# A change to a kernel

A Trainium2 kernel in raw Bass. Each change is traced through the code before it is run; then its result is given, and at the end why.

## The inputs

From the reference program:

~~~python
kernel_name = 'mk_cond_resid_d4_seqx_r4_e2dbf8'
~~~

The reference program's inputs, by name, type and shape:

~~~text
x: float32 [64, 64, 512]
itok_B_1_198: int32 [64]
itok_Bx257_0_4111: int32 [64, 257]
itok_B_37_3939: int32 [64]
itok_B_0_15: int32 [64]
itok_B_0_6: int32 [64]
L0_cond_weights: float32 [200, 64, 64]
L1_cond_Wq: float32 [512, 512]
L1_cond_Wk: float32 [256, 512]
L1_cond_Wv: float32 [256, 512]
L1_cond_Wo: float32 [512, 512]
L1_cond_q_norm_scale: float32 [64]
L1_cond_k_norm_scale: float32 [64]
L1_cond_k_blocks: float32 [4112, 4, 16, 64]
L1_cond_v_blocks: float32 [4112, 4, 16, 64]
L2_cond_W: float32 [16, 512, 512]
L2_cond_b: float32 [16, 512]
L3_cond_W: float32 [512, 512]
L3_cond_A: float32 [8, 16, 512]
L3_cond_Bm: float32 [8, 512, 16]
L3_cond_scalings: float32 [8]
~~~

## The kernel

This version passes the check below. Parts that the changes do not touch are left out, as marked.

~~~python
from contextlib import ExitStack
import concourse.bass as bass
from concourse import mybir
F32 = mybir.dt.float32
I32 = mybir.dt.int32
F32R = mybir.dt.float32r
BF16 = mybir.dt.bfloat16
ALU = mybir.AluOpType
ACT = mybir.ActivationFunctionType
AXX = mybir.AxisListType.X
NB, T, D = 64, 64, 512
PAIRS = NB // 2
P = 128
KC = D // P
H, G, HD = 8, 4, 64
GP = G // 2
BLOCK, NBLK, NPOOL = 16, 257, 4112
# ... lines 18 to 22 left out
CH = SPAN // 3
NCH = 3
# ... lines 25 to 33 left out
KVW = 2 * G * HD
# ... lines 35 to 50 left out
def at(tile, per_tile, i):
    return tile * per_tile + (i + 1)
def wait(eng, sem, value):
    if isinstance(value, int) and value <= 0:
        return
    eng.wait_ge(sem, value)
def wait_all(eng, passed, *pairs):
    for sem, value in pairs:
        wait(eng, sem, value)
    eng.sem_inc(passed, 1)
def exact_products(mm, out, pairs, start, stop):
    todo = [(l, r) for lh, ll, rh, rl in pairs for l, r in ((lh, rh), (lh, rl), (ll, rh))]
    for i, (l, r) in enumerate(todo):
        last = mm(out, l, r, start=start and i == 0, stop=stop and i == len(todo) - 1)
    return last
def build(nc, t, out):
    ctx = ExitStack()
    with ctx:
        def sb(name, shape, dt=F32):
            return ctx.enter_context(nc.sbuf_tensor(name, shape, dt))
        def sem(name):
            return ctx.enter_context(nc.semaphore(name))
        bank = [ctx.enter_context(nc.psum_tensor(f"bank{i}", [P, 512], F32)) for i in range(8)]
        x1_d = nc.dram_tensor("x1_scratch", [PAIRS, P, D], F32).ap()
        qt_d = nc.dram_tensor("qt_scratch", [PAIRS, P, D], F32).ap()
        kv_d = nc.dram_tensor("kv_scratch", [NB * T, KVW], F32).ap()
# ... lines 77 to 79 left out
        kvd_v = kv_d.rearrange("(n p) f -> n p f", p=P)
        out_v = out.rearrange("(n p) f -> n p f", p=P)
        w0_v = t["w0"].rearrange("(s c) d -> s c d", c=T)
        w2_v = t["w2"].rearrange("(e p) f -> e p f", p=P)
        b2_v = t["b2"].unsqueeze(1).to_broadcast([E, T, D])
# ... lines 85 to 88 left out
        idxT = sb("idxT", [CH, 2 * NCH, NB], I32)
# ... lines 90 to 92 left out
        KVE = sb("KVE", [CH, 2 * NCH * KVW])
        idxs_e = sb("idxs_e", [CH, 2, 2 * NCH], I32)
        QT = sb("QT", [P, 2, KC, T])
# ... lines 96 to 120 left out
        s_ve = sem("values_out_of_psum")
# ... lines 122 to 126 left out
        s_sum = sem("rotation_summed")
        s_rsum = sem("rotation_half")
        s_ri = sem("norm_ready")
# ... lines 130 to 132 left out
        s_x1 = sem("x1_ready")
        s_xtp = sem("x1_turned")
        s_xt = sem("x1t_ready")
        s_qps = sem("q_done")
        s_kvps = sem("kv_done")
        s_qe = sem("q_copied")
        s_kve = sem("kv_copied")
        s_var = sem("variance_ready")
        s_sd = sem("deviation_ready")
# ... lines 142 to 147 stand in the diff
        s_qto = sem("qt_out")
        s_kvo = sem("kv_out")
        s_reg_e = [sem(f"gather_args{i}") for i in range(2)]
        s_old_e = [sem(f"kv_old{i}") for i in range(2)]
        s_new_e = [sem(f"kv_new{i}") for i in range(2)]
        pa = ExitStack()
        with pa:
            def sa(name, shape, dt=F32):
                return pa.enter_context(nc.sbuf_tensor(name, shape, dt))
            wlr = sa("wlr", [P, NWL])
            wqkv = wlr[:, 0:KC * 1024].rearrange("p (k n) -> p k n", k=KC)
            wqh = sa("wqh", [P, KC, 1024], F32R)
            wql = sa("wql", [P, KC, 1024], F32R)
            bd = sa("bd", [P, P])
            X = sa("X", [P, D])
            X1 = sa("X1", [P, D])
            XTH = sa("XTH", [P, KC, P], F32R)
            XTL = sa("XTL", [P, KC, P], F32R)
            QK = sa("QK", [P, H + G, HD])
            SQ = sa("SQ", [P, H + G, HD])
            RT = sa("RT", [P, H + G, HD])
            SW = sa("SW", [P, H + G, HD])
            KVR = sa("KVR", [P, KVW])
            QR = sa("QR", [P, H, HD])
            ss = sa("ss", [P, H + G])
# ... lines 173 to 178 stand in the diff
            nsc = sa("nsc", [P, 2, HD])
            nscn = sa("nscn", [P, 2, HD])
            kvb = sa("kvb", [P, PAIRS], I32)
            cond = sa("cond", [1, NB], I32)
            pos = sa("pos", [P, PAIRS])
            trig = sa("trig", [P, 5, PAIRS, HD // 2])
            ang, tr, trk = trig[:, 0], trig[:, 1:3], trig[:, 3:5]
# ... lines 186 to 216 left out
            shared = KVE[0:NB, 0:(WSLOTS - 1) * NB * SLOTS // 2].bitcast(BF16)
# ... lines 218 to 223 left out
            none, some = (trig[0:CH, 3 + i, :, :].rearrange("p b c -> p (b c)")[:, 0:NCH * NB] for i in range(2))
# ... lines 225 to 234 left out
            def bodies(eng, body, between={}):
                cuts = sorted({1, PAIRS - 3, PAIRS - 2, PAIRS - 1, PAIRS} | set(between))
                begin = 0
                for cut in cuts:
# ... lines 239 to 244 left out
                    begin = cut + 1
                    if cut in between:
                        between[cut]()
            def has_pair(q):
                return not isinstance(q, int) or 0 <= q < PAIRS
            def in_turn(*parts):
                def run():
# ... lines 252 to 257 stand in the diff
            @block.vector
            def _(dve):
                n = [0]
                def step(ins, name=None):
                    n[0] += 1
                    ins.then_inc(s_prep, 1)
                    if name:
# ... lines 265 to 274 left out
                def angles(a, b):
                    w = b - a
                    x, y, z = ang[:, a:b], tr[:, :, a:b], trk[:, :, a:b]
                    step(v.tensor_tensor(x, pos[:, a:b].unsqueeze(2).to_broadcast([P, w, HD // 2]),
                                         inv[:, :].unsqueeze(1).to_broadcast([P, w, HD // 2]), ALU.mult))
                    yield
                    both(lambda k, turn: v.tensor_scalar(z[:, k], x, 1.0 / (2 * PI), turn, ALU.mult, ALU.add))
                    yield
                    both(lambda k, turn: v.tensor_scalar(z[:, k], z[:, k], MAGIC, MAGIC, ALU.add, ALU.subtract))
                    yield
                    both(lambda k, turn: v.scalar_tensor_tensor(y[:, k], z[:, k], -C1, x, ALU.mult, ALU.add))
                    yield
                    both(lambda k, turn: v.scalar_tensor_tensor(y[:, k], z[:, k], -C2, y[:, k], ALU.mult, ALU.add))
                    yield
                    both(lambda k, turn: v.tensor_scalar(y[:, k], y[:, k], turn * 2 * PI, 3.1415925, ALU.add, ALU.min))
# ... lines 290 to 294 left out
                rest = angles(EARLY, PAIRS)
                def tables(a, b):
                    hh = HD // 2
                    for q in range(2):
                        def w(tile, c):
                            return tile[:, q, c:c + hh].unsqueeze(1).to_broadcast([P, b - a, hh])
                        v.tensor_tensor(tab1[:, q, a:b, 0:hh], trk[:, 1, a:b], w(nsc, 0), ALU.mult)
                        v.tensor_tensor(tab1[:, q, a:b, hh:HD], trk[:, 1, a:b], w(nsc, hh), ALU.mult)
                        v.tensor_tensor(tab2[:, q, a:b, 0:hh], trk[:, 0, a:b], w(nsc, 0), ALU.mult)
                        step(v.tensor_tensor(tab2[:, q, a:b, hh:HD], trk[:, 0, a:b], w(nscn, hh), ALU.mult))
                def indices():
                    dve.wait_ge(s_wq, KC)
                    dve.wait_ge(s_const, N_CONST)
                    for i_, f_, j_, g_ in ((kvi, kvf, ti, slot0), (kri, krf, kr2, kr3)):
                        step(v.tensor_copy(f_[:, :], i_[:, :]))
                        yield
                        step(v.tensor_scalar(j_[:, :], f_[:, :], float(1 - WINDOW), 0.0, ALU.add, ALU.max))
# ... lines 312 to 320 left out
                    step(v.scalar_tensor_tensor(rw[:, :], slotw[:, :], -float(BLOCK), kvf[:, :], ALU.mult, ALU.add))
                    yield
                    step(v.scalar_tensor_tensor(krf[:, :], kr3[:, :], float(BLOCK), krf[:, :], ALU.mult, ALU.subtract))
                    yield
                    step(v.tensor_scalar(moff[:, :], krf[:, :], float(A_MAX), None, ALU.add))
# ... lines 326 to 329 left out
                    step(v.scalar_tensor_tensor(row21[:, :], pmf[0:NB, 0:1], float(RUNS), slot0[:, :],
                                                ALU.mult, ALU.add))
                    yield
                    step(v.scalar_tensor_tensor(row5[:, :], pmf[0:NB, 0:1], float(WRUNS), slotw[:, :],
                                                ALU.mult, ALU.add), "rows")
# ... lines 335 to 348 left out
                    step(v.tensor_scalar(c80[:, :, 0, :], by_slot, pmf[0:NB, 0:1], None, ALU.mult))
                    yield
                    step(v.scalar_tensor_tensor(c80[:, :, 1, :], u80[:, :].rearrange("p (a b) -> p a b", a=WSLOTS),
                                                1.0, by_slot, ALU.add, ALU.mult))
# ... lines 353 to 358 left out
                    for i in range(WSLOTS):
                        step(v.tensor_scalar(ew[:, :], twb[:, :], tab5[:, i:i + 1], None, ALU.is_equal))
                        yield
                        step(v.scalar_tensor_tensor(later[:, i, :], f257[:, :], mxf[:, i:i + 1], ew[:, :],
                                                    ALU.is_lt, ALU.mult), "later")
# ... lines 364 to 371 left out
                    for part in range(2):
                        step(v.scalar_tensor_tensor(uc[:, :, part, 0:BLOCK], beaten, 0.0, c80[:, :, part, :],
                                                    ALU.is_equal, ALU.mult), "uc")
                    yield
                    io = f257[:, 0:BLOCK].unsqueeze(1).to_broadcast([NB, SLOTS, BLOCK])
                    step(v.scalar_tensor_tensor(phys[:, :, :], tab21[:, :].unsqueeze(2).to_broadcast([NB, SLOTS, BLOCK]),
                                                float(BLOCK), io, ALU.mult, ALU.add))
# ... lines 379 to 384 left out
                    lw, old = (bank[k][0:CH, 0:NCH * NB] for k in (5, 6))
                    step(v.tensor_scalar(none, lw, 0.0, BIG, ALU.is_equal, ALU.mult))
                    step(v.tensor_scalar(some, lw, 0.0, BIG, ALU.is_gt, ALU.mult))
                    yield
                    step(v.scalar_tensor_tensor(idxT[:, NCH:2 * NCH, :].rearrange("p c b -> p (c b)"), lw, -1.0, none,
                                                ALU.add, ALU.add))
                    v.tensor_tensor(idxT[:, 0:NCH, :].rearrange("p c b -> p (c b)"), old, some, ALU.add
# ... lines 392 to 399 left out
                    step(v.tensor_scalar(adapt[:, :], adf[:, :], pnf[:, 0:1], scal[:, 0:1], ALU.is_equal, ALU.mult))
                    yield
                def first(q):
                    dve.wait_ge(s_xin, at(q, 16, 15))
                    dve.wait_ge(s_l0, at(q, 1, 0))
                    wait(dve, s_x1o, 16 * q)
                    wait(dve, s_xtp, q)
                    v.tensor_tensor(X1[:, :], bank[0][:, :], X[:, :], ALU.add).then_inc(s_x1, 1)
                def turned(q):
                    dve.wait_ge(s_xth, at(q, 1, 0))
                    v.tensor_tensor(XTL[:, :, :].rearrange("p a b -> p (a b)"), bank[1][:, :],
                                    XTH[:, :, :].rearrange("p a b -> p (a b)").bitcast(F32),
                                    ALU.subtract).then_inc(s_xt, 1)
                R = 5
                def rotated(p, a, b, q, which):
                    dst, tab = ((RT, tab1), (SW, tab2))[which - 1]
                    v.tensor_tensor(dst[:, a:b, :], QK[:, a:b, :],
                                    tab[:, q, bass.ds(p, 1), :].to_broadcast([P, b - a, HD]),
                                    ALU.mult).then_inc(s_rope, 1)
# ... lines 419 to 449 stand in the diff
                                    ALU.mult).then_inc(s_qr, 1)
                def body(p):
                    if is_last(p):
                        return keys_then_queries(p)
                    if has_pair(p):
                        dve.wait_ge(s_qe, at(p, 1, 0))
                        wait(dve, s_sum, p)
                        rotated(p, 0, H, 0, 2)
                        wait(dve, s_qr, p)
                        rotated(p, 0, H, 0, 1)
                    if has_pair(p + 1) and not (isinstance(p, int) and p == 0):
                        turned(p + 1)
                    if not has_pair(p):
                        return
                    dve.wait_ge(s_kve, at(p, 1, 0))
                    rotated(p, H, H + G, 1, 1)
                    rotated(p, H, H + G, 1, 2)
                    v.tensor_reduce(ss[:, :], SQ[:, :, :], AXX, ALU.add).then_inc(s_rope, 1)
                    dve.wait_ge(s_rope, at(p, R, R - 1))
                    v.tensor_scalar(var[:, :], ss[:, :], 1.0 / HD, EPS, ALU.mult, ALU.add).then_inc(s_var, 1)
                    if has_pair(p + 2):
                        first(p + 2)
                    dve.wait_ge(s_sd, at(p, 1, 0))
                    v.reciprocal(ri[:, :], sd[:, :]).then_inc(s_ri, 1)
                def split(high, low, raw):
                    return v.tensor_tensor(low, raw, high.bitcast(F32), ALU.subtract)
                def weight_low(k):
                    dve.wait_ge(s_wqh, k + 1)
                    split(wqh[:, k, :], wql[:, k, :], wqkv[:, k, :]).then_inc(s_wq, 1)
# ... lines 479 to 485 left out
                step(v.tensor_scalar(pos[:, :], kvb[:, :], pmf[:, 0:1], None, ALU.add))
# ... lines 487 to 491 left out
                step(v.tensor_scalar(nsc[:, :, :], nsc[:, :, :], 1.0, None, ALU.add))
                step(v.tensor_scalar(nscn[:, :, :], nsc[:, :, :], -1.0, None, ALU.mult))
# ... lines 494 to 506 left out
                def late_low(i):
                    def run():
                        dve.wait_ge(s_wlh, i + 1)
                        part = slice(i * 1024, (i + 1) * 1024)
                        split(wlh[:, part], wll[:, part], wlr[:, part]).then_inc(s_wl, 1)
                    return run
                between = {p: go_on(1, rest) for p in (0, 1, 2, 4)}
                between.update({3: lambda: tables(EARLY // 2, EARLY), 5: go_on(2, rest),
                                6: in_turn(go_on(1, rest), go_on(5))})
                between.update({7: more_tables(EARLY, 12), 9: more_tables(12, 16), 12: more_tables(16, 20),
                                13: more_tables(20, 24), 14: more_tables(24, 28), 22: more_tables(28, PAIRS)})
# ... lines 518 to 525 stand in the diff
            def _(sp):
                sp.dma_start(cond[:, :], t["cond"].rearrange("(o b) -> o b", o=1)).then_inc(s_cond, 16)
                sp.dma_start(X[:, :], x_v[0]).then_inc(s_xin, 16)
                def blocks(q):
                    numbers = [sp.value_load(cond[0:1, bass.ds(q * 2 + half, 1)], min_val=0, max_val=S0 - 1)
                               for half in range(2)]
                    wait(sp, s_l0, q)
                    for half, number in enumerate(numbers):
                        part = slice(half * T, (half + 1) * T)
                        sp.dma_start(bd[part, part], w0_v[bass.ds(number, 1)]).then_inc(s_bd, 16)
# ... lines 536 to 538 left out
                sp.dma_start(kvb[0:T, :], t["kv2"][0, :].partition_broadcast(T)).then_inc(s_posin, 16)
                sp.dma_start(kvb[T:P, :], t["kv2"][1, :].partition_broadcast(T)).then_inc(s_posin, 16)
                sp.dma_start(inv[:, :], t["inv"].partition_broadcast(P)).then_inc(s_posin, 16)
                for dst, src in (
# ... lines 543 to 548 left out
                ):
                    sp.dma_start(dst, src).then_inc(s_small, 16)
                sp.dma_start(eid[:, :], t["id"].rearrange("(o b) -> o b", o=1)).then_inc(s_wlate, 16)
                blocks(1)
                sp.wait_ge(s_x1, 1)
                sp.dma_start(X[:, :], x_v[1]).then_inc(s_xin, 16)
                sp.dma_start(x1_d[0], X1[:, :]).then_inc(s_x1o, 16)
                def store_qt(q):
                    sp.wait_ge(s_qt, at(q, 1, 0))
                    sp.dma_start(qt_d[bass.ds(q, 1)], QT[:, :, :, :].rearrange("p b c t -> p (b c t)")
                                 ).then_inc(s_qto, 16)
                def body(p):
                    if has_pair(p + 2):
                        blocks(p + 2)
                    if has_pair(p + 1):
                        sp.wait_ge(s_x1, at(p + 1, 1, 0))
# ... lines 565 to 576 stand in the diff
                    sp.dma_start(tabw_d, tab5[:, :]).then_inc(s_tabout, 16)
                def tables_in():
                    sp.wait_ge(s_tabout, 32)
                    sp.dma_start(twb[:, :], tabw_d.rearrange("b s -> (b s)").partition_broadcast(NB)
                                 ).then_inc(s_tabin, 16)
                    sp.dma_start(trb[:, :, :].rearrange("p b s -> p (b s)"),
                                 tab_d.rearrange("b s -> (b s)").partition_broadcast(NB)).then_inc(s_tabin, 16)
                def late_weights(*loads):
                    def run():
                        sp.wait_ge(s_lw, 3)
                        for dst, src in loads:
                            sp.dma_start(dst, src).then_inc(s_wlate, 16)
# ... lines 589 to 597 left out
                store_qt(PAIRS - 1)
                sp.wait_ge(s_x1o, 16 * PAIRS)
                sp.wait_ge(s_kvo, 16 * PAIRS)
            @block.gpsimd
            def _(pool):
# ... lines 603 to 609 left out
                counting(pm[0:T, :], 0, 0, 1)
                counting(pm[T:P, :], 0, 0, 1)
# ... lines 612 to 616 left out
                for tile, step, base, up in ((i257[:, :], 1, 0, 0),
                                             (i80i[:, :], 1, 0, 0), (bco[:, :], 0, 1, T), (mxi[:, :], 1, 0, WSLOTS),
# ... lines 619 to 623 left out
                for h, value in enumerate((float(T), 1.0)):
                    m = shiftf[2 * BLOCK * h:2 * BLOCK * (h + 1), :]
                    make(nc.gpsimd.affine_select(out=m, in_=m, compare_op=ALU.not_equal, fill=value,
                                                 base=(SPER - 1) * BLOCK, pattern=[[-1, SHIFTW]], channel_multiplier=1))
                for j in range(2):
                    m = mask[T * j:T * (j + 1), :]
                    make(nc.gpsimd.affine_select(out=m, in_=m, compare_op=ALU.is_ge, fill=NEG, base=A_MAX,
                                                 pattern=[[-1, MASKW]], channel_multiplier=1))
                    make(nc.gpsimd.affine_select(out=m, in_=m, compare_op=ALU.is_ge, fill=NEG,
                                                 base=WINDOW - 1 - A_MAX, pattern=[[1, MASKW]],
# ... lines 634 to 656 stand in the diff
                def pages():
                    pool.wait_ge(s_prep, PREP["rows"])
                    for out_, table, rows, runs in ((tabi21, "tab21", row21, RUNS), (tabi5, "tab5", row5, WRUNS)):
                        pool.indirect_dma_start(
                            out=out_[:, :], out_offset=None, in_=t[table],
                            in_offset=bass.IndirectOffsetOnAxis(ap=rows[:, 0:1], axis=0),
                            bounds_check=NB * runs - 1, oob_is_err=False).then_inc(s_tabg, 16)
                def first_rows(b, c):
                    def run():
                        if c == 0:
                            pool.wait_ge(s_idx, 1)
                            nc.gpsimd.tensor_copy(idxs_e[:, b, :], idxT[:, :, b:b + 1].rearrange("p a o -> p (a o)")
                                                  ).then_inc(s_reg_e[b], 1)
                            pool.wait_ge(s_reg_e[b], 1)
                        a = (b * NCH + c) * KVW
                        pool.indirect_dma_start(
                            out=KVE[:, a:a + KVW], out_offset=None, in_=t["pool"],
                            in_offset=bass.IndirectOffsetOnAxis(ap=idxs_e[:, b, c:c + 1], axis=0),
                            bounds_check=NPOOL * BLOCK - 1, oob_is_err=False).then_inc(s_old_e[b], 16)
                    return run
                early = {25: first_rows(0, 0), 26: in_turn(first_rows(0, 1), first_rows(0, 2))}
# ... lines 678 to 691 stand in the diff
                    return nc.scalar.activation(dst, src, ACT.Copy)
                def turned(q):
                    act.wait_ge(s_xtp, at(q, 1, 0))
                    wait(act, s_kvps, q)
                    copy(XTH[:, :, :].rearrange("p a b -> p (a b)"), bank[1][:, :]).then_inc(s_xth, 1)
                for k in range(KC):
                    act.dma_start(wqkv[:, k, :], t["wqkv"][k * P:(k + 1) * P, :]).then_inc(s_wqkv[k], 16)
                for k in range(KC):
                    act.wait_ge(s_wqkv[k], 16)
                    copy(wqh[:, k, :], wqkv[:, k, :]).then_inc(s_wqh, 1)
# ... lines 702 to 705 left out
                sines(1, 0, EARLY)
                def late_high(i):
                    def run():
                        act.wait_ge(s_wlate, 16 * 5)
                        part = slice(i * 1024, (i + 1) * 1024)
                        copy(wlh[:, part], wlr[:, part]).then_inc(s_wlh, 1)
                    return run
# ... lines 713 to 724 stand in the diff
                    copy(QK[:, 0:H, :], bq)
                    nc.scalar.activation(SQ[:, 0:H, :], bq, ACT.Square).then_inc(s_qe, 1)
                    act.wait_ge(s_qto, 16 * (p - 1))
                    act.wait_ge(s_qtp, p)
                    copy(QT[:, :, :, :].rearrange("p b c t -> p c b t"),
                         bank[4][:, :].rearrange("p (c b t) -> p c b t", c=KC, b=2)).then_inc(s_qt, 1)
                    act.wait_ge(s_var, p + 2)
                    nc.scalar.activation(sd[:, 0:H], var[:, 0:H], ACT.Sqrt).then_inc(s_sd, 1)
                def body(p):
                    if is_last(p):
                        return keys_then_queries(p)
                    if has_pair(p):
                        act.wait_ge(s_qps, at(p, 1, 0))
                        wait(act, s_rope, 5 * p)
                        copy(QK[:, 0:H, :], bq)
                        nc.scalar.activation(SQ[:, 0:H, :], bq, ACT.Square).then_inc(s_qe, 1)
                        act.wait_ge(s_kvps, at(p, 1, 0))
                        copy(QK[:, H:H + G, :], bk)
                        nc.scalar.activation(SQ[:, H:H + G, :], bk, ACT.Square).then_inc(s_kve, 1)
                    if has_pair(p + 1):
                        turned(p + 1)
                    if has_pair(p - 1):
                        wait(act, s_qto, 16 * (p - 1))
                        act.wait_ge(s_qtp, at(p - 1, 1, 0))
                        copy(QT[:, :, :, :].rearrange("p b c t -> p c b t"),
                             bank[4][:, :].rearrange("p (c b t) -> p c b t", c=KC, b=2)).then_inc(s_qt, 1)
                    if has_pair(p):
                        act.wait_ge(s_var, at(p, 1, 0))
                        nc.scalar.activation(sd[:, :], var[:, :], ACT.Sqrt).then_inc(s_sd, 1)
                        wait(act, s_kvo, 16 * p)
                        copy(KVR[:, G * HD:KVW], bank[3][:, G * HD:KVW]).then_inc(s_ve, 1)
                bodies(act, body, {6: lambda: sines(2, EARLY, PAIRS)} |
                       {26: in_turn(late_high(0), late_high(1))} | {p: late_high(p - 25) for p in (27, 28, 29)})
            @block.tensor
            def _(pe):
                mm = nc.tensor.matmul
                def counts():
                    pe.wait_ge(s_prep, PREP["later"])
                    for i2 in range(WSLOTS):
                        for i in range(WSLOTS):
                            last = mm(bank[5][0:NB, i2 * BLOCK:(i2 + 1) * BLOCK],
# ... lines 766 to 768 left out
                def writers():
                    pe.wait_ge(s_prep, PREP["uc"])
                    for n in range(3):
                        for i in range(WSLOTS):
                            last = mm(bank[5 + n][0:NB, 0:SPLACE], uc[:, i, :, :].rearrange("p h u -> p (h u)"),
# ... lines 774 to 776 left out
                def placed():
                    pe.wait_ge(s_prep, PREP["parts"])
                    by = parts[:, :].rearrange("p (b c j) -> p j c b", c=NCH, j=SPER)
                    out_ = bank[5][0:CH, 0:NCH * NB].rearrange("p (c b) -> p c b", c=NCH)
                    for j in range(SPER):
                        at_ = (SPER - 1 - j) * BLOCK
                        mm(out_, shift[:, at_:at_ + CH], by[:, j], start=(j == 0), stop=(j == SPER - 1))
                    flat_ = phys[:, :, :].rearrange("p a b -> p (a b)")
                    for c in range(NCH):
# ... lines 786 to 789 left out
                def l0(q):
                    pe.wait_ge(s_xin, at(q, 16, 15))
                    pe.wait_ge(s_bd, at(q, 32, 31))
                    wait(pe, s_x1, q)
                    mm(bank[0][:, :], bd[:, :], X[:, :], start=True, stop=True).then_inc(s_l0, 1)
                def xt(q):
                    pe.wait_ge(s_x1, at(q, 1, 0))
                    wait(pe, s_xt, q)
                    for k in range(KC):
                        last = nc.tensor.transpose(bank[1][:, k * P:(k + 1) * P], X1[:, k * P:(k + 1) * P],
# ... lines 800 to 807 stand in the diff
                    if has_pair(p):
                        pe.wait_ge(s_xt, at(p, 1, 0))
                        if is_last(p):
                            keys_and_values(p)
                        wait(pe, s_qe, p)
                        for k in range(KC):
                            if isinstance(p, int) and p == 0:
                                pe.wait_ge(s_wq, k + 1)
                            last = exact_products(mm, bank[2][:, :], [(XTH[:, k, :], XTL[:, k, :], wqh[:, k, 0:512],
# ... lines 817 to 820 left out
                        if not is_last(p):
                            keys_and_values(p)
                    if has_pair(p + 1):
                        xt(p + 1)
                    if has_pair(p + 2):
                        l0(p + 2)
                    if has_pair(p - 1):
                        pe.wait_ge(s_qr, at(p - 1, 1, 0))
                        wait(pe, s_qt, p - 1)
# ... lines 830 to 834 left out
                def busy(n):
                    for _ in range(n):
                        mm(bank[6][:, 0:P], ident[:, :], ident[:, :], start=True, stop=True)
# ... lines 838 to 845 left out
        with pb:
            def sbt(name, shape, dt=F32):
                return pb.enter_context(nc.sbuf_tensor(name, shape, dt))
            KV = [KVE[:, i * NCH * KVW:(i + 1) * NCH * KVW].rearrange("p (c f) -> p c f", c=NCH) for i in range(2)]
            KV += [sbt(f"KV{i}", [CH, NCH, KVW]) for i in range(2, 4)]
            idxs = [idxs_e[:, i, :] for i in range(2)] + [sbt(f"idxs{i}", [CH, 2 * NCH], I32) for i in range(2, 4)]
            FM = [sbt(f"FM{i}", [P, SPAN]) for i in range(4)]
            QB = [sbt(f"QB{i}", [P, 2, KC, T]) for i in range(2)]
# ... lines 854 to 856 left out
            PT = [sbt(f"PT{i}", [CH, NCH, P]) for i in range(2)]
            OTH = sbt("OTH", [P, KC, 2, T], F32R)
            OTL = sbt("OTL", [P, KC, 2, T], F32R)
# ... lines 860 to 870 left out
            XT2 = sbt("XT2", [P, KC, 2, T])
            XTH3 = sbt("XTH3", [P, KC, P], F32R)
            XTL3 = sbt("XTL3", [P, KC, P], F32R)
            XAM = sbt("XAM", [P, 2, T])
# ... lines 875 to 878 left out
            s_old = s_old_e + [sem(f"kv_old{i}") for i in range(2, 4)]
            s_new = s_new_e + [sem(f"kv_new{i}") for i in range(2, 4)]
# ... lines 881 to 915 left out
            def bodies(eng, body):
                for n in range(4):
                    body(Pair(n // 2, n % 2), True, n >= 1, n >= 2)
                with eng.Fori(2, PAIRS // 2 - 1) as i:
                    body(Pair(i, 0), True, True, True)
                    body(Pair(i, 1), True, True, True)
                for n in range(PAIRS - 2, PAIRS + 2):
                    body(Pair(n // 2, n % 2), n < PAIRS, n <= PAIRS, True)
            def last_pair(pr):
                return isinstance(pr.n, int) and pr.n == PAIRS - 1
            @block.gpsimd
            def _(pool):
                def places(pr, b):
                    k, n = 2 * pr.par + b, pr.n * 2 + b
                    wait_all(pool, s_pass_pool, (s_new[k], 16 * NCH * pr.i))
                    nc.gpsimd.tensor_copy(idxs[k][:, :], idxT[:, :, bass.ds(n, 1)].rearrange("p a o -> p (a o)")
                                          ).then_inc(s_reg[k], 1)
                def body(pr, attention, dense, adapted):
# ... lines 934 to 938 left out
                    def held(b):
                        k = 2 * pr.par + b
                        wait_all(pool, s_pass_pool, (s_pv, used(b)), (s_reg[k], at(pr.i, 1, 0)))
                        for c in range(NCH):
                            pool.indirect_dma_start(
                                out=KV[k][:, c, :], out_offset=None, in_=t["pool"],
                                in_offset=bass.IndirectOffsetOnAxis(ap=idxs[k][:, c:c + 1], axis=0),
                                bounds_check=NPOOL * BLOCK - 1, oob_is_err=False).then_inc(s_old[k], 16)
                    def fresh(b):
                        k = 2 * pr.par + b
                        wait_all(pool, s_pass_pool, (s_old[k], at(pr.i, 16 * NCH, 16 * NCH - 1)))
                        for c in range(NCH):
                            pool.indirect_dma_start(
                                out=KV[k][:, c, :], out_offset=None, in_=kv_d,
                                in_offset=bass.IndirectOffsetOnAxis(ap=idxs[k][:, NCH + c:NCH + c + 1], axis=0),
                                bounds_check=NB * T - 1, oob_is_err=False).then_inc(s_new[k], 16)
                    first = isinstance(p, int) and p == 0
                    if not first:
                        held(0)
# ... lines 958 to 963 stand in the diff
                        fresh(1)
                bodies(pool, body)
            @block.sync
            def _(sp):
                def queries(pr):
                    wait(sp, s_s, 8 * (pr.n - 1))
                    sp.dma_start(QB[pr.par][:, :, :, :].rearrange("p b c t -> p (b c t)"),
                                 qt_d[bass.ds(pr.n, 1)]).then_inc(s_qin[pr.par], 16)
                def store(q):
                    sp.wait_ge(s_xo, at(q, 1, 0))
                    sp.dma_start(out_v[bass.ds(q, 1)], XO[:, :]).then_inc(s_ost, 16)
                def windows(pr):
                    for b in range(2):
                        k, n = 2 * pr.par + b, pr.n * 2 + b
                        m0 = sp.value_load(moff[0:1, bass.ds(n, 1)], min_val=0, max_val=A_MAX)
                        wait(sp, s_mx, 8 * (pr.n - 2) + 4 * (b + 1))
                        sp.dma_start(FM[k][:, :], mask[:, bass.ds(m0, SPAN)]).then_inc(s_fm[k], 16)
                queries(Pair(0, 0))
                windows(Pair(0, 0))
                def body(pr, attention, dense, adapted):
                    p = pr.n
                    def landed(b):
                        ahead = pr.move(1 + b)
                        if not (isinstance(p, int) and ahead.n >= PAIRS):
                            wait(sp, s_old[2 * ahead.par + 1 - b], at(ahead.i, 16 * NCH, 16 * NCH - 1))
                    def weights(b):
                        e = sp.value_load(eid[0:1, bass.ds(p * 2 + b, 1)], min_val=0, max_val=E - 1)
                        wait(sp, s_l2, p - 1)
                        landed(b)
                        sp.dma_start(W2[pr.par][b][:, :], w2_v[bass.ds(e, 1)]).then_inc(s_w2in[pr.par][b], 16)
                    def bias_rows():
                        numbers = [sp.value_load(eid[0:1, bass.ds(p * 2 + b, 1)], min_val=0, max_val=E - 1)
                                   for b in range(2)]
                        wait(sp, s_xbb, p)
                        for b, e in enumerate(numbers):
                            sp.dma_start(BB[b * T:(b + 1) * T, :], b2_v[bass.ds(e, 1)]).then_inc(s_bb, 16)
                    if isinstance(p, int) and p == 0:
                        sp.wait_ge(s_new[1], 16 * NCH)
# ... lines 1002 to 1007 left out
                    wait(sp, s_x2, p)
                    sp.dma_start(XB1[:, :], x1_d[bass.ds(p, 1)]).then_inc(s_x1in, 16)
                    if isinstance(p, int) and p == 0:
                        sp.wait_ge(s_qto, 16 * PAIRS)
# ... lines 1012 to 1017 left out
                sp.wait_ge(s_ost, 16 * PAIRS)
            @block.scalar
            def _(act):
                def copy(dst, src):
                    return nc.scalar.activation(dst, src, ACT.Copy)
                def keys(pr, b, gp):
                    act.wait_ge(s_ktp, at(pr.n, 4, 2 * b + gp))
                    copy(KT[b][:, gp, :], bank[4][:, 0:SPAN]).then_inc(s_kt, 1)
                def exp(p, u):
                    act.wait_ge(s_m, at(p, 8, u))
                    wait(act, s_ptp, p * 8 + u - 1)
                    nc.scalar.activation(PR[u % 2][:, :], SM[u % 2][:, :], ACT.Exp, bias=nb[:, u:u + 1],
                                         scale=SCALE, accum_out=rs[:, u:u + 1]).then_inc(s_e, 1)
                def probs(p, u):
                    act.wait_ge(s_ptp, at(p, 8, u))
                    wait(act, s_pv, p * 8 + u - 1)
                    copy(PT[u % 2][:, :, :].rearrange("p c t -> p (c t)"),
                         bank[2 + u % 2][0:CH, 0:NCH * P]).then_inc(s_pt, 1)
                def heads(p, b):
                    act.wait_ge(s_pv, at(p, 8, 4 * b + 3))
                    wait(act, s_o, p)
                    copy(OTH[:, :, b, :], bank[5][:, 0:256].rearrange("p (c t) -> p c t", c=KC)).then_inc(s_oth, 1)
                def body(pr, attention, dense, adapted):
                    p, q, r = pr.n, pr.n - 1, pr.n - 2
                    if adapted:
                        act.wait_ge(s_x3p, at(r, 1, 0))
                        copy(XTH3[:, :, :].rearrange("p k t -> p (k t)"), bank[7][:, :]).then_inc(s_xt3h, 1)
# ... lines 1045 to 1064 left out
                    if dense:
                        act.wait_ge(s_x2p, at(q, 1, 0))
                        copy(XT2[:, :, :, :].rearrange("p k b t -> p (k b t)"), bank[7][:, :]).then_inc(s_xt2, 1)
# ... lines 1068 to 1079 left out
            def _(dve):
# ... lines 1081 to 1083 left out
                def masked(pr, u):
# ... lines 1085 to 1090 left out
                    v.tensor_scalar(nb[:, u:u + 1], mx[:, u:u + 1], -SCALE, None, ALU.mult).then_inc(s_m, 1)
                def norm(p, j):
                    dve.wait_ge(s_e, at(p, 8, 2 * j + 1))
                    v.reciprocal(rinv[:, 2 * j:2 * j + 2], rs[:, 2 * j:2 * j + 2]).then_inc(s_rinv, 1)
                    dve.wait_ge(s_rinv, at(p, 4, j))
                    for g2 in range(2):
                        v.tensor_scalar(PR[g2][:, :], PR[g2][:, :], rinv[:, 2 * j + g2:2 * j + g2 + 1], None,
                                        ALU.mult).then_inc(s_pn, 1)
# ... lines 1099 to 1102 left out
                def x3(q):
                    dve.wait_ge(s_l2, at(q, 1, 0))
                    v.tensor_tensor(XB3[:, :], bank[6][:, :], XBB[:, :], ALU.add).then_inc(s_x3, 1)
                def body(pr, attention, dense, adapted):
# ... lines 1107 to 1118 left out
                    if adapted:
                        dve.wait_ge(s_xa, at(r, 1, 0))
                        v.tensor_tensor(XAM[:, :, :], bank[7][:, 0:P].rearrange("p (b t) -> p b t", b=2),
                                        adapt[:, bass.ds(r * 2, 2)].unsqueeze(2).to_broadcast([P, 2, T]),
                                        ALU.mult).then_inc(s_xam, 1)
# ... lines 1124 to 1133 left out
                    if adapted:
                        dve.wait_ge(s_l3, at(r, 1, 0))
                        dve.wait_ge(s_x3, at(r, 1, 0))
                        wait(dve, s_ost, 16 * r)
                        v.tensor_tensor(XO[:, :], bank[6][:, :], XB3[:, :], ALU.add).then_inc(s_xo, 1)
# ... lines 1139 to 1141 left out
                    if dense:
                        dve.wait_ge(s_o, at(q, 1, 0))
                        dve.wait_ge(s_x1in, at(q, 16, 15))
                        v.tensor_tensor(XB2[:, :], bank[7][:, :], XB1[:, :], ALU.add).then_inc(s_x2, 1)
# ... lines 1146 to 1148 left out
                    if dense:
                        dve.wait_ge(s_x2, at(q, 1, 0))
                        dve.wait_ge(s_bb, at(q, 32, 31))
                        wait(dve, s_x3, q)
                        v.tensor_tensor(XBB[:, :], XB2[:, :], BB[:, :], ALU.add).then_inc(s_xbb, 1)
# ... lines 1154 to 1162 left out
            def _(pe):
                mm = nc.tensor.matmul
# ... lines 1165 to 1171 left out
                def keys(pr, b, gp):
                    k = 2 * pr.par + b
                    if gp == 0:
                        pe.wait_ge(s_new[k], at(pr.i, 16 * NCH, 16 * NCH - 1))
# ... lines 1176 to 1179 left out
                def scores(pr, j):
# ... lines 1181 to 1184 left out
                    wait(pe, s_mx, p * 8 + 2 * j)
                    for g2 in range(2):
                        rows = slice(g2 * HD, (g2 + 1) * HD)
                        mm(bank[g2][:, 0:SPAN],
                           QB[pr.par][rows, b, 2 * gp:2 * gp + 2, :].rearrange("p c t -> p (c t)"),
                           KT[b][rows, gp, :], start=True, stop=True).then_inc(s_s, 1)
                def turn(p, u):
                    pe.wait_ge(s_pn, at(p, 8, u))
                    wait(pe, s_pt, p * 8 + u - 1)
# ... lines 1194 to 1197 left out
                def values(pr, j):
                    p, b, gp = pr.n, j // 2, j % 2
                    pe.wait_ge(s_pt, at(p, 8, 2 * j + 1))
                    if gp == 0:
                        wait(pe, s_ot, 2 * p + b)
# ... lines 1203 to 1218 left out
                def expert(pr, a, b):
                    if a == 0:
                        pe.wait_ge(s_xt2, at(pr.n, 1, 0))
                        wait(pe, s_xo, pr.n - 1)
# ... lines 1223 to 1304 left out
def kernel(**inputs):
# ... lines 1306 to 1309 left out
    cond, tab, kv = a["itok_B_1_198"], a["itok_Bx257_0_4111"], a["itok_B_37_3939"]
# ... lines 1311 to 1314 left out
    def rows(pool):
# ... lines 1316 to 1348 left out
~~~

## The check

Each version is built for the chip and then run in the instruction-level simulator with its race detector on. The run must end, and the outputs must be finite and agree with the reference within bounds. A version can fail by a data race, a semaphore race, a deadlock, NaN or inf, wrong values, a read of memory that it has not written, or a refusal by the build. The simulator fills memory that was never written with NaN and refuses most reads of bytes that still belong to an earlier tile. The race detector takes semaphore waits and drains, with what follows from them, as order. Queue order serves between TensorE's matmuls and transposes, except in the row-tile case below; on another engine it does not order a compute instruction's write after an earlier compute instruction's read, whatever the distance. It also counts as data races, when nothing orders them, two engines on one PSUM bank and 32-partition quadrant, reads included; two matmuls from different row tiles of one tiling mode into one bank and quadrant; and two Pool instructions in which different Q7 cores both read or both write the same 16 partitions, the cores being counted from each operand's start partition. A wait on an engine's compute instruction covers its earlier compute instructions. Most reads of SBUF or PSUM bytes last written under another tensor's name are refused, padding included.

## Change 1, to the kernel above

~~~diff
--- before.py
+++ after.py
@@ -142,6 +142,7 @@
         s_rope = sem("rope_step")
         s_qr = sem("rotated_ready")
         s_kr = sem("keys_rotated")
+        s_krl = sem("last_keys_rotated")
         s_qtp = sem("q_turned")
         s_qt = sem("qt_ready")
         s_x1o = sem("x1_out")
@@ -173,6 +174,7 @@
             var = sa("var", [P, H + G])
             sd = sa("sd", [P, H + G])
             ri = sa("ri", [P, H + G])
+            riL = sa("riL", [P, G])
             tab1 = sa("tab1", [P, 2, PAIRS, HD])
             tab2 = sa("tab2", [P, 2, PAIRS, HD])
             inv = sa("inv", [P, HD // 2])
@@ -252,6 +254,7 @@
                     for part in parts:
                         part()
                 return run
+            RTL, SWL = (X1[:, i * G * HD:(i + 1) * G * HD].rearrange("p (g d) -> p g d", g=G) for i in range(2))
             def is_last(p):
                 return isinstance(p, int) and p == PAIRS - 1
             PREP = {}
@@ -419,31 +422,40 @@
                 def variance(a, b):
                     v.tensor_scalar(var[:, a:b], ss[:, a:b], 1.0 / HD, EPS, ALU.mult, ALU.add).then_inc(s_var, 1)
                 def keys_then_queries(p):
+                    hh, done = HD // 2, R * p
                     dve.wait_ge(s_kve, p + 1)
+                    dve.wait_ge(s_x1o, 16 * PAIRS)
+                    dve.wait_ge(s_xtp, PAIRS)
+                    for dst, tab in (RTL, tab1), (SWL, tab2):
+                        v.tensor_tensor(dst, QK[:, H:H + G, :], tab[:, 1, p:p + 1, :].to_broadcast([P, G, HD]),
+                                        ALU.mult).then_inc(s_rope, 1)
+                    v.tensor_reduce(ss[:, H:H + G], SQ[:, H:H + G, :], AXX, ALU.add).then_inc(s_rope, 1)
+                    dve.wait_ge(s_rope, done + 3)
+                    variance(H, H + G)
+                    v.tensor_tensor(RTL[:, :, 0:hh], RTL[:, :, 0:hh], SWL[:, :, hh:HD], ALU.add).then_inc(s_rope, 1)
+                    v.tensor_tensor(RTL[:, :, hh:HD], RTL[:, :, hh:HD], SWL[:, :, 0:hh], ALU.add).then_inc(s_rope, 1)
+                    dve.wait_ge(s_sd, p + 1)
+                    v.reciprocal(riL[:, :], sd[:, H:H + G]).then_inc(s_ri, 1)
+                    dve.wait_ge(s_rope, done + 5)
+                    dve.wait_ge(s_ri, p + 1)
+                    v.tensor_tensor(X[:, 0:G * HD].rearrange("p (g d) -> p g d", g=G), RTL,
+                                    riL[:, :].unsqueeze(2).to_broadcast([P, G, HD]), ALU.mult).then_inc(s_krl, 1)
+                    dve.wait_ge(s_qe, p + 1)
+                    v.tensor_reduce(ss[:, 0:H], SQ[:, 0:H, :], AXX, ALU.add).then_inc(s_rope, 1)
+                    dve.wait_ge(s_rope, done + 6)
+                    variance(0, H)
                     dve.wait_ge(s_sum, p)
                     dve.wait_ge(s_qr, p)
-                    rotated(p, H, H + G, 1, 1)
-                    rotated(p, H, H + G, 1, 2)
-                    v.tensor_reduce(ss[:, H:H + G], SQ[:, H:H + G, :], AXX, ALU.add).then_inc(s_rope, 1)
-                    dve.wait_ge(s_rope, R * p + 3)
-                    variance(H, H + G)
-                    dve.wait_ge(s_sd, p + 1)
-                    v.reciprocal(ri[:, H:H + G], sd[:, H:H + G]).then_inc(s_ri, 1)
-                    dve.wait_ge(s_qe, p + 1)
-                    v.tensor_reduce(ss[:, 0:H], SQ[:, 0:H, :], AXX, ALU.add).then_inc(s_rope, 1)
-                    dve.wait_ge(s_rope, R * p + 4)
-                    variance(0, H)
                     rotated(p, 0, H, 0, 1)
                     rotated(p, 0, H, 0, 2)
-                    hh = HD // 2
-                    dve.wait_ge(s_rope, R * p + 6)
+                    dve.wait_ge(s_rope, done + 8)
                     v.tensor_tensor(RT[:, 0:H, 0:hh], RT[:, 0:H, 0:hh], SW[:, 0:H, hh:HD], ALU.add
                                     ).then_inc(s_rope, 1)
                     v.tensor_tensor(RT[:, 0:H, hh:HD], RT[:, 0:H, hh:HD], SW[:, 0:H, 0:hh], ALU.add
                                     ).then_inc(s_rope, 1)
                     dve.wait_ge(s_sd, p + 2)
                     v.reciprocal(ri[:, 0:H], sd[:, 0:H]).then_inc(s_ri, 1)
-                    dve.wait_ge(s_rope, R * p + 8)
+                    dve.wait_ge(s_rope, done + 10)
                     dve.wait_ge(s_ri, p + 2)
                     dve.wait_ge(s_qtp, p)
                     v.tensor_tensor(QR[:, :, :], RT[:, 0:H, :], ri[:, 0:H].unsqueeze(2).to_broadcast([P, H, HD]),
@@ -518,8 +530,8 @@
                 between.update({8: go_on(11), 10: go_on(8), 11: go_on(1)})
                 between.update({15: go_on(4), 16: go_on(4), 17: go_on(3), 18: go_on(2), 19: go_on(2), 20: go_on(2)})
                 between.update({21: go_on(1), 23: go_on(2), 26: go_on(4)})
-                between.update({27: late_low(0), 28: in_turn(late_low(1), late_low(2)), 29: late_low(3),
-                                30: late_low(4)})
+                between.update({27: late_low(0), 28: late_low(1), 29: late_low(2),
+                                31: in_turn(late_low(3), late_low(4))})
                 bodies(dve, body, between)
                 assert next(work, "end") == "end"
             @block.sync
@@ -565,12 +577,18 @@
                         sp.dma_start(x1_d[bass.ds(p + 1, 1)], X1[:, :]).then_inc(s_x1o, 16)
                     if has_pair(p + 2):
                         sp.dma_start(X[:, :], x_v[bass.ds(p + 2, 1)]).then_inc(s_xin, 16)
-                    if has_pair(p - 2):
+                    if has_pair(p - 2) and not is_last(p - 1):
                         store_qt(p - 2)
                     if has_pair(p - 1):
-                        sp.wait_ge(s_kr, at(p - 1, 1, 0))
+                        if is_last(p - 1):
+                            sp.wait_ge(s_krl, 1)
+                        else:
+                            sp.wait_ge(s_kr, at(p - 1, 1, 0))
                         sp.wait_ge(s_ve, at(p - 1, 1, 0))
-                        sp.dma_start(kvd_v[bass.ds(p - 1, 1)], KVR[:, :]).then_inc(s_kvo, 16)
+                        rows = X if is_last(p - 1) else KVR
+                        sp.dma_start(kvd_v[bass.ds(p - 1, 1)], rows[:, :]).then_inc(s_kvo, 16)
+                    if is_last(p - 1):
+                        store_qt(p - 2)
                 def tables_out():
                     sp.wait_ge(s_prep, PREP["tables"])
                     sp.dma_start(tab_d, tab21[:, :]).then_inc(s_tabout, 16)
@@ -634,23 +652,20 @@
                                                  channel_multiplier=-1))
                 assert made[0] == N_CONST
                 def body(p):
-                    if not has_pair(p):
+                    if not has_pair(p) or is_last(p):
                         return
                     hh = HD // 2
                     g = nc.gpsimd
-                    a = H if is_last(p) else 0
-                    pool.wait_ge(s_rope, at(p, 5, 1 if is_last(p) else 3))
-                    g.tensor_tensor(RT[:, a:, 0:hh], RT[:, a:, 0:hh], SW[:, a:, hh:HD], ALU.add).then_inc(s_rsum, 1)
+                    pool.wait_ge(s_rope, at(p, 5, 3))
+                    g.tensor_tensor(RT[:, :, 0:hh], RT[:, :, 0:hh], SW[:, :, hh:HD], ALU.add).then_inc(s_rsum, 1)
                     pool.wait_ge(s_rsum, at(p, 1, 0))
-                    g.tensor_tensor(RT[:, a:, hh:HD], RT[:, a:, hh:HD], SW[:, a:, 0:hh], ALU.add).then_inc(s_sum, 1)
+                    g.tensor_tensor(RT[:, :, hh:HD], RT[:, :, hh:HD], SW[:, :, 0:hh], ALU.add).then_inc(s_sum, 1)
                     pool.wait_ge(s_sum, at(p, 1, 0))
                     pool.wait_ge(s_ri, at(p, 1, 0))
                     wait(pool, s_kvo, 16 * p)
                     g.tensor_tensor(KVR[:, 0:G * HD].rearrange("p (g d) -> p g d", g=G), RT[:, H:H + G, :],
                                     ri[:, H:H + G].unsqueeze(2).to_broadcast([P, G, HD]),
                                     ALU.mult).then_inc(s_kr, 1)
-                    if is_last(p):
-                        return
                     wait(pool, s_qtp, p)
                     g.tensor_tensor(QR[:, :, :], RT[:, 0:H, :], ri[:, 0:H].unsqueeze(2).to_broadcast([P, H, HD]),
                                     ALU.mult).then_inc(s_qr, 1)
@@ -678,14 +693,12 @@
                 early.update({27 + c: first_rows(1, c) for c in range(NCH)})
                 bodies(pool, body, {9: pages} | early)
                 pool.wait_ge(s_kvo, 16 * PAIRS)
-                for b in range(2):
-                    pool.wait_ge(s_old_e[b], 16 * NCH)
-                    for c in range(NCH):
-                        a = (b * NCH + c) * KVW
-                        pool.indirect_dma_start(
-                            out=KVE[:, a:a + KVW], out_offset=None, in_=kv_d,
-                            in_offset=bass.IndirectOffsetOnAxis(ap=idxs_e[:, b, NCH + c:NCH + c + 1], axis=0),
-                            bounds_check=NB * T - 1, oob_is_err=False).then_inc(s_new_e[b], 16)
+                pool.wait_ge(s_old_e[0], 16 * NCH)
+                for c in range(NCH):
+                    pool.indirect_dma_start(
+                        out=KVE[:, c * KVW:(c + 1) * KVW], out_offset=None, in_=kv_d,
+                        in_offset=bass.IndirectOffsetOnAxis(ap=idxs_e[:, 0, NCH + c:NCH + c + 1], axis=0),
+                        bounds_check=NB * T - 1, oob_is_err=False).then_inc(s_new_e[0], 16)
             @block.scalar
             def _(act):
                 def copy(dst, src):
@@ -713,12 +726,13 @@
                 bq = bank[2][:, :].rearrange("p (h d) -> p h d", h=H)
                 bk = bank[3][:, 0:G * HD].rearrange("p (g d) -> p g d", g=G)
                 def keys_then_queries(p):
+                    bk = bank[6][:, 0:G * HD].rearrange("p (g d) -> p g d", g=G)
                     act.wait_ge(s_kvps, p + 1)
                     act.wait_ge(s_rope, 5 * p)
                     copy(QK[:, H:H + G, :], bk)
                     nc.scalar.activation(SQ[:, H:H + G, :], bk, ACT.Square).then_inc(s_kve, 1)
-                    act.wait_ge(s_kvo, 16 * p)
-                    copy(KVR[:, G * HD:KVW], bank[3][:, G * HD:KVW]).then_inc(s_ve, 1)
+                    act.wait_ge(s_x1, PAIRS)
+                    copy(X[:, G * HD:KVW], bank[6][:, G * HD:KVW]).then_inc(s_ve, 1)
                     act.wait_ge(s_var, p + 1)
                     nc.scalar.activation(sd[:, H:H + G], var[:, H:H + G], ACT.Sqrt).then_inc(s_sd, 1)
                     act.wait_ge(s_qps, p + 1)
@@ -800,8 +814,9 @@
                                                    ident[:, :])
                     last.then_inc(s_xtp, 1)
                 def keys_and_values(p):
-                    wait(pe, s_ve, p)
-                    exact_products(mm, bank[3][:, :], [(XTH[:, k, :], XTL[:, k, :], wqh[:, k, 512:1024],
+                    if not is_last(p):
+                        wait(pe, s_ve, p)
+                    exact_products(mm, bank[6 if is_last(p) else 3][:, :], [(XTH[:, k, :], XTL[:, k, :], wqh[:, k, 512:1024],
                                                         wql[:, k, 512:1024]) for k in range(KC)],
                                    True, True).then_inc(s_kvps, 1)
                 def body(p):
@@ -958,6 +973,8 @@
                         places(pr, 1)
                         fresh(0)
                         held(1)
+                    else:
+                        fresh(1)
                     if not last_pair(pr):
                         places(pr.move(1), 0)
                     if not first:
~~~

### Trace

1. The diff, in order.
   - New semaphore `s_krl`; new tile `riL` [128, 4] F32, 16 data bytes per partition.
   - `RTL` and `SWL`: views of X1, columns 0:256 and 256:512.
   - DVE `keys_then_queries`: keys rotate in X1, the half sums move to DVE, the product goes to X columns 0:256. It touches ss, var, sd and s_rope/s_ri/s_krl/s_x1o/s_xtp.
   - `late_low` moves: 27:0, 28:1, 29:2, 31:3 and 4.
   - SP: the last kv row block is stored from X after s_krl; `store_qt(30)` follows it.
   - Pool: `body(31)` returns at once.
   - Pool tail: only b=0 gathers fresh rows; `fresh(1)` moves to phase two, first pair.
   - ACT: last keys and values are read from bank 6; values go to X 256:512 after s_x1.
   - PE: last `keys_and_values` writes bank 6 without waiting on s_ve.

2. X1 reuse. PAIRS=32 and the last p is 31. Does anything still read X1 at the first RTL write? X1 for pair 31 is written by `first(31)` in DVE body 29. Its readers are the SP store to `x1_d[31]` in SP body 30 and PE `xt(31)` in PE body 30. The waits `s_x1o, 16 * PAIRS` = 512 and `s_xtp, PAIRS` = 32 cover both in full. Each X1 store is ordered by `wait(dve, s_x1o, 16 * q)`, so 512 means every store landed. Closed.

3. s_rope counts, done = 155. RTL and SWL give 156 and 157, the key reduce 158; the wait done+3 = 158 comes before `variance(H, H + G)` and both adds. The adds give 159 and 160. The first writes RTL 0:32 and reads SWL 32:64 of each head; the second writes RTL 32:64 and reads SWL 0:32, so they are disjoint. The wait done+5 = 160 precedes the product. The query reduce gives 161, waited as done+6. The rotations give 162 and 163, waited as done+8; the half sums give 164 and 165, waited as done+10. The counts match, and Pool's largest wait is now 5*30+4 = 154.

4. Statistics. `var[:, H:]` was last read by ACT's Sqrt of pair 30, and DVE waited s_sd 31 in body 30. ACT writes sd[:, H:] after s_var 32, a DVE increment later than the pair 30 reciprocal that read sd, so that read is covered. `riL` is written after s_sd 32 and read after s_ri 32; its one reader sees it under its own name. The query reciprocal writes ri after DVE's `s_qr` wait for 31, which covers Pool's reads of ri and RT. Query rotation into RT and SW keeps `s_sum, p` and `s_qr, p` ahead of it.

5. X as the row buffer. X of pair 31 is read by PE `l0(31)` and by DVE `first(31)`. DVE waited s_l0 before that add, and the add raises s_x1 to 32. ACT's `act.wait_ge(s_x1, PAIRS)` therefore covers both readers. DVE's own write is covered because s_x1o 512 follows SP's wait on s_x1 32. No later load into X exists, since the load needs `has_pair(p + 2)`. DVE fills 0:256 and ACT 256:512, exactly KVW=512. SP waits s_krl 1 and s_ve 32, so the store reads written bytes only.

6. Bank 6. Does a reader or another engine meet the last keys matmul? Printed users before it are `writers`, `busy` and DVE's read of `old`. The `old` read feeds idxT, and Pool consumes s_idx at cut 25. PE body 31 first waits s_xt 32, which DVE gives in `turned(31)` of body 30, after that read. ACT reads bank 6 after s_kvps 32. PE then works on banks 2 and 4. The calls of `busy` are in lines left out; a call after body 31 would clash with ACT's read, but no printed line shows one. The dropped s_ve wait guarded bank 3, which pair 31 no longer writes. ACT may read PSUM, and all output dtypes stay 4 bytes.

7. QK and SQ key parts. ACT waits s_rope 155 before overwriting them, which is pair 30's reduce and covers the rotations before it. DVE waits s_kve 32. The table slices for pair 31 come from cut 22 and lie behind many DVE waits since then.

8. SP order. For p=31, `is_last(30)` is false: store_qt(29), then the pair 30 rows from KVR after s_kr 31. For p=32: s_krl, s_ve 32, the X store, store_qt(30), then store_qt(31). Is there a cycle? s_krl needs s_kve 32 and s_sd 32. ACT reaches both before its `s_qto, 16*(p-1)` = 480 wait, and 480 needs store 29 only, from SP body 31. ACT body 32 waits s_qto 496, given by store_qt(30), which needs s_qt 31 from ACT body 31. PE body 32 needs s_qr 32, from DVE after s_qtp 31. No cycle.

9. s_kvo. Stores 30 and 31 may be in flight together, a case where the Trainium skill's page "DMA: Bandwidth & Descriptors" warns that a partial count proves nothing. The old waits for 16*31 are gone on ACT and on Pool. The remaining later waits are for 512, which needs every increment. The waits for 480 precede s_kr 31 and s_ve 31, which gate store 30. No semaphore race.

10. Pool's early return. s_sum and s_kr stop at 31. DVE waits s_sum 31; SP takes s_krl instead of s_kr 32. DVE alone adds the 32nd s_qr, after waiting for 31.

11. Late weights. Lows 3 and 4 run after DVE body 31 and wait s_wlh 4 and 5, raised at ACT cuts 28 and 29. ACT waits on none of the lows there, so no hang. They stay inside the phase one block, in the same order 0 to 4, so wlr is still allocated and s_wl reaches 5.

12. Fresh rows of b=1. The phase one wait on s_old_e[1] left with its gather. In phase two `fresh(1)` at pair 0 has k=1, i=0 and waits s_old[1] 48, all three gathers. It uses idxs_e[:, 1, 3:6] and KVE columns 1536:3072, the bytes formerly used. Both tiles come from `sb`, so they outlive phase one. Pool waited s_kvo 512 earlier in its stream, so kv_d is complete. SP waits `s_new[1], 16 * NCH` and PE waits s_new[1] 48, each supplied once. Does the else double a gather? Non-first pairs keep their later `fresh(1)` under `if not first`, so pair 0 issues it once. The reuse in `places` for pair 2, b=1 waits s_new[1] 48.

13. Operands and space. The DVE pairs are SBUF tensors starting at partition 0. Growth is one small tile and one semaphore.

14. Forecast. No printed line leaves an access open. The riskiest new access is rotating into X1, closed by `dve.wait_ge(s_x1o, 16 * PAIRS)` and `dve.wait_ge(s_xtp, PAIRS)`; the residual doubt is the unseen calls of `busy` on bank 6. A pass is expected.

Verdict before the run: it passes the check (chance of passing: 82 in 100).

### Result

The version passed the check. It also gave the right result on a Trainium2 chip.

## Why change 1 passed

A near version failed with a data race:

~~~text
RaceCondition: Single-core race (core 0)
WRITE(ri) without proper synchronization with prior op READ(ri) which is Pool instruction #157, but this WRITE is only synchronized with Pool instructions through #153.
Prior Instruction I-1707 :  PL TensorTensor wait:S[kv_out]>=480 out=[dt.float32@KVR_set:[[512, 128], [1, 256]]] in=[dt.float32@RT_set+512:[[768, 128], [1, 256]], dt.float32@ri_set+8:[[12, 128], [1, 4], [0, 64]]] op=AluOpType.mult  update:S[keys_rotated]++1
Current Instruction I-953 : DVE Reciprocal wait:S[deviation_ready]>=32 out=[dt.float32@ri_set+8:[[12, 128], [1, 4]]] in=[dt.float32@sd_set+8:[[12, 128], [1, 4]]]  update:S[norm_ready]++1
~~~

From that version to this one:

~~~diff
--- before.py
+++ after.py
@@ -143,4 +143,5 @@
         s_qr = sem("rotated_ready")
         s_kr = sem("keys_rotated")
+        s_krl = sem("last_keys_rotated")
         s_qtp = sem("q_turned")
         s_qt = sem("qt_ready")
@@ -174,4 +175,5 @@
             sd = sa("sd", [P, H + G])
             ri = sa("ri", [P, H + G])
+            riL = sa("riL", [P, G])
             tab1 = sa("tab1", [P, 2, PAIRS, HD])
             tab2 = sa("tab2", [P, 2, PAIRS, HD])
@@ -434,9 +436,9 @@
                     v.tensor_tensor(RTL[:, :, hh:HD], RTL[:, :, hh:HD], SWL[:, :, 0:hh], ALU.add).then_inc(s_rope, 1)
                     dve.wait_ge(s_sd, p + 1)
-                    v.reciprocal(ri[:, H:H + G], sd[:, H:H + G]).then_inc(s_ri, 1)
+                    v.reciprocal(riL[:, :], sd[:, H:H + G]).then_inc(s_ri, 1)
                     dve.wait_ge(s_rope, done + 5)
                     dve.wait_ge(s_ri, p + 1)
                     v.tensor_tensor(X[:, 0:G * HD].rearrange("p (g d) -> p g d", g=G), RTL,
-                                    ri[:, H:H + G].unsqueeze(2).to_broadcast([P, G, HD]), ALU.mult).then_inc(s_kr, 1)
+                                    riL[:, :].unsqueeze(2).to_broadcast([P, G, HD]), ALU.mult).then_inc(s_krl, 1)
                     dve.wait_ge(s_qe, p + 1)
                     v.tensor_reduce(ss[:, 0:H], SQ[:, 0:H, :], AXX, ALU.add).then_inc(s_rope, 1)
@@ -579,5 +581,8 @@
                         store_qt(p - 2)
                     if has_pair(p - 1):
-                        sp.wait_ge(s_kr, at(p - 1, 1, 0))
+                        if is_last(p - 1):
+                            sp.wait_ge(s_krl, 1)
+                        else:
+                            sp.wait_ge(s_kr, at(p - 1, 1, 0))
                         sp.wait_ge(s_ve, at(p - 1, 1, 0))
                         rows = X if is_last(p - 1) else KVR
~~~

The riskiest place is DVE's early key reciprocal for pair 31. It now runs before `dve.wait_ge(s_sum, p)` and `dve.wait_ge(s_qr, p)`, so Pool's pair 30 product into KVR may still be reading `ri[:, H:H + G]`.

The near version wrote those columns, and its message names the pair. The DVE Reciprocal, waiting `deviation_ready` >= 32, writes `ri_set+8`. Pool TensorTensor #157, waiting `kv_out` >= 480 (16*30), reads it. DVE was ordered only through Pool #153.

The passing version writes `v.reciprocal(riL[:, :], sd[:, H:H + G])` and multiplies from `riL`, which Pool never touches. `ri[:, 0:H]` is written only after `s_qr` has reached 31. Pool raises that on its pair 30 QR product, issued after the KVR product, and the check says that a wait on an engine's compute instruction covers its earlier compute instructions.

In the kernel before the change, `dve.wait_ge(s_qr, p)` stood ahead of the key reciprocal and protected the same columns.

The deciding rule, from the check's text and the message, is that a write needs a semaphore path from another engine's earlier read. The architecture page also says that the engines run in parallel and synchronize only through semaphores.

The trace in hindsight. Step 4 decided it: `riL` has a single reader, and `ri` is rewritten only after `s_qr` reaches 31. It was thin, because it never said that Pool's pair 30 product can still be reading the key columns of `ri` when DVE's early reciprocal runs. Steps 2, 5 and 10 soundly closed the reuse of X1, the reuse of X, and the counts of `s_sum`, `s_kr` and `s_qr`.



Step 6 rested on left-out calls of `busy`. The pass settles that doubt for the checker, and the chip gave the right result. Step 11 saw no ACT wait on the lows in printed lines only, and step 12 took later pairs' `fresh(1)` from partly omitted code.

To carry over. When work moves from one engine to another ahead of an existing wait, list every buffer that the moved instructions write and find the previous iteration's readers on other engines. Each write needs either a wait or a draining barrier, remaining or added, that covers those readers or storage that they do not read (in PSUM, in another bank or 32-partition quadrant).
